# A change to a kernel

A Trainium2 kernel in raw Bass. Each change is traced through the code before it is run; then its result is given, and at the end why.

## The inputs

From the reference program:

~~~python
kernel_name = 'mk_lm_tower_d4_tok_ids768_r4_a88902'
~~~

The reference program's inputs, by name, type and shape:

~~~text
x: int32 [16, 128]
L0_tok_token_emb_table: float32 [119547, 192]
L0_tok_token_type_emb_table: float32 [2, 192]
L0_tok_full_position_emb_table: float32 [128, 192]
L0_attn_Wq: float32 [192, 192]
L0_attn_bq: float32 [192]
L0_attn_Wk: float32 [192, 192]
L0_attn_bk: float32 [192]
L0_attn_Wv: float32 [192, 192]
L0_attn_bv: float32 [192]
L0_ffn_router_w: float32 [16, 192]
L0_ffn_w1: float32 [192, 3072]
L0_ffn_w2: float32 [3072, 192]
L1_attn_norm_w: float32 [192]
L1_attn_norm_b: float32 [192]
L1_attn_in_w: float32 [768, 192]
L1_attn_conv_w: float32 [384, 4]
L1_attn_conv_b: float32 [384]
L1_attn_xproj_w: float32 [44, 384]
L1_attn_dt_w: float32 [384, 12]
L1_attn_dt_b: float32 [384]
L1_attn_A_log: float32 [384, 16]
L1_attn_D: float32 [384]
L1_attn_out_w: float32 [192, 384]
L1_ffn_Wr: float32 [8, 192]
L1_ffn_W1: float32 [8, 768, 192]
L1_ffn_b1: float32 [8, 768]
L1_ffn_W2: float32 [8, 192, 768]
L1_ffn_b2: float32 [8, 192]
L1_ffn_sW1: float32 [768, 192]
L1_ffn_sb1: float32 [768]
L1_ffn_sW2: float32 [192, 768]
L1_ffn_sb2: float32 [192]
L2_attn_w_qkv: float32 [576, 192]
L2_attn_b_qkv: float32 [576]
L2_attn_w_proj: float32 [192, 192]
L2_attn_b_proj: float32 [192]
L2_ffn_P: float32 [8, 192, 16]
L2_ffn_C: float32 [8, 64, 16]
L2_ffn_W1: float32 [8, 64, 16, 32]
L2_ffn_b1: float32 [8, 64, 32]
L2_ffn_W2: float32 [8, 64, 32, 16]
L2_ffn_b2: float32 [8, 64, 16]
L2_ffn_G1: float32 [128, 64]
L2_ffn_g1b: float32 [64]
L2_ffn_G2: float32 [64, 192]
L2_ffn_g2b: float32 [192]
L3_attn_w_qkv: float32 [192, 2304]
L3_attn_scale: float32 [12]
L3_attn_w_out: float32 [768, 192]
L3_attn_b_out: float32 [192]
L3_ffn_switch_w: float32 [192, 8]
L3_ffn_switch_b: float32 [8]
L3_ffn_w1: float32 [8, 192, 768]
L3_ffn_b1: float32 [8, 768]
L3_ffn_w2: float32 [8, 768, 192]
L3_ffn_b2: float32 [8, 192]
~~~

## The kernel

This version passes the check below. Parts that the changes do not touch are left out, as marked.

~~~python
from contextlib import ExitStack
import concourse.bass as bass
from concourse import mybir
# ... lines 4 to 9 stand in the diff
ACT = mybir.ActivationFunctionType
AX = mybir.AxisListType
P = 128
NB = 16
D = 192
DC = 96
NG = 4
GS = NB // NG
GT = GS * P
T = NB * P
LN_EPS = 1e-5
BIG = 3.0e38
RND = 1.5 * 2.0 ** 23
LN2_HI, LN2_LO = 0.693359375, -2.12194440e-4
class Chain:
    def __init__(self, eng, sem):
        self.eng, self.sem, self.base, self.n = eng, sem, 0, 0
    def round(self, i, per_round, before=0):
        assert self.n == before
        self.base, self.n = before + i * per_round, 0
        self.per_round = per_round
    def end_round(self, before=0):
        assert self.n == self.per_round, self.n
        self.n = before
    def after(self, rounds):
        self.base, self.n = rounds * self.per_round, 0
    def step(self, ins):
        self.n += 1
        ins.then_inc(self.sem, 1)
        self.eng.wait_ge(self.sem, self.base + self.n)
class Stage:
    def __init__(self, nc, name):
        self.nc, self.name, self.ctx, self.sems = nc, name, ExitStack(), []
    def __enter__(self):
        self.ctx.__enter__()
        return self
    def __exit__(self, *a):
        self.ctx.__exit__(*a)
# ... lines 48 to 50 left out
    def sb(self, name, shape, dt=F32):
        return self.ctx.enter_context(self.nc.sbuf_tensor(f"{self.name}_{name}", shape, dt))
    def psum(self, name, shape, dt=F32):
        return self.ctx.enter_context(self.nc.psum_tensor(f"{self.name}_{name}", shape, dt))
    def sem(self, name):
        self.sems.append(self.nc.alloc_semaphore(f"{self.name}_{name}"))
        return self.sems[-1]
    def block(self):
        return self.ctx.enter_context(self.nc.Block())
def along(ap, axis, shape):
    return ap.unsqueeze(axis).to_broadcast(shape)
def embed_stage(nc, m, a):
    with Stage(nc, "emb") as s:
        ids = s.sb("ids", [P, NB], I32)
# ... lines 65 to 84 left out
        def _(pool):
            pool.wait_ge(ids_in, 16)
            for b in range(NB):
                nc.gpsimd.indirect_dma_start(
                    m.h[:, b, :], None, a["table"],
                    bass.IndirectOffsetOnAxis(ap=ids[:, b:b + 1], axis=0)).then_inc(rows_in, 16)
# ... lines 91 to 96 left out
        def _(v):
# ... lines 98 to 100 left out
            nc.vector.tensor_scalar(sep[:], ids_f[:], 102.0, None, ALU.is_equal).then_inc(sep_ready, 1)
            v.wait_ge(seg_ready, 1)
            for t in range(2):
                c.step(nc.vector.tensor_scalar(seg_is[:, t, :], counts[:, 0:NB], float(t), None, ALU.is_equal))
            v.wait_ge(rows_in, 16 * NB)
            v.wait_ge(consts_in, 80)
            c.step(nc.vector.tensor_tensor(m.h[:], m.h[:], along(pos[:], 1, [P, NB, D]), ALU.add))
# ... lines 108 to 119 left out
def exp_steps(nc, c, x, n, p, bits):
# ... lines 121 to 130 left out
def norm_stage(nc, m, a, name, src=None, router=None, n_routes=0, affine=None, want_xn=False, add_src=False):
    src = m.h if src is None else src
    with Stage(nc, name) as s:
# ... lines 134 to 145 left out
        if affine is not None:
            gain = s.sb("gain", [P, D])
            shift = s.sb("shift", [P, D])
# ... lines 149 to 159 left out
        def _(sp):
            if router is not None:
                sp.dma_start(wr[:], a[router]).then_inc(w_in, 16)
            if affine is not None:
                sp.dma_start(gain[:], a[affine[0]]).then_inc(w_in, 16)
                sp.dma_start(shift[:], a[affine[1]]).then_inc(w_in, 16)
# ... lines 166 to 228 left out
        def _(act):
            act.wait_ge(var_ready, 1)
            nc.scalar.activation(std[:], var[:], ACT.Sqrt).then_inc(std_ready, 1)
            with act.Fori(0, NG // 2) as i:
                for k in range(2):
# ... lines 234 to 237 left out
                    nc.scalar.activation(cols[k][:], turned[k][0:DC], ACT.Copy).then_inc(cols_ready[k], 1)
                if router is not None:
                    for k in range(2):
                        g = 2 * i + k
                        act.wait_ge(cols_routed[k], i + 1)
                        nc.scalar.activation(
                            m.logits[:, bass.ds(g * GS, GS), 0:n_routes],
                            route_ps[k][:, 0:GS * n_routes].rearrange("p (t e) -> p t e", e=n_routes),
                            ACT.Copy).then_inc(logits_kept[k], 1)
        @block.gpsimd
        def _(pool):
            with pool.Fori(0, NG // 2) as i:
                for k in range(2):
                    g = 2 * i + k
                    if want_xn:
                        pool.wait_ge(rows_ready[k], i + 1)
                        nc.gpsimd.tensor_copy(m.xn[:, bass.ds(g * GS, GS), :], rows[k][:]).then_inc(rows_kept[k], 1)
                    pool.wait_ge(cols_ready[k], i + 1)
                    nc.gpsimd.tensor_copy(m.xt[:, :, bass.ds(g * GT, GT)], cols[k][:]).then_inc(cols_kept[k], 1)
# ... lines 257 to 264 left out
def gate_stage(nc, m, a, name, E, top, tie, soft_first, bias=None, keep_probs=False, keep_rank=False):
    with Stage(nc, name) as s:
# ... lines 267 to 271 left out
        whole, part, bits = s.sb("whole", [P, NB, E]), s.sb("part", [P, NB, E]), s.sb("bits", [P, NB, E], I32)
        work = s.sb("work", [P, 2, NB, E, E])
        tie_sb = s.sb("tie", [P, E, E])
        bias_sb = s.sb("bias", [P, E])
# ... lines 276 to 279 left out
        def _(sp):
            sp.dma_start(tie_sb[:], a[tie]).then_inc(tie_in, 16)
            if bias:
                sp.dma_start(bias_sb[:], a[bias]).then_inc(tie_in, 16)
# ... lines 284 to 312 left out
def experts_stage(nc, m, a, name, tiles, func, w1, w2):
    E, NT = len(tiles), sum(tiles)
    NUP = 3
    assert NT % NUP == 0
    with Stage(nc, name) as s:
# ... lines 318 to 324 left out
        cleared = s.sem("cleared")
# ... lines 326 to 329 left out
        def _(sp):
# ... lines 331 to 333 left out
            sp.dma_start(place, fresh).then_inc(cleared, 16)
            sp.wait_ge(cleared, 16)
        @block.gpsimd
        def _(pool):
            with pool.Fori(0, NG) as g:
                pool.wait_ge(up_ready, g * NT)
                nc.gpsimd.tensor_copy(xg[:], m.xt[:, :, bass.ds(g * GT, GT)]).then_inc(xg_ready, 1)
# ... lines 341 to 367 left out
        def _(act):
            act.wait_ge(w_in, 32)
            act.sem_inc(h_ready, NUP)
# ... lines 371 to 395 left out
def grouped_stage(nc, m, a):
    with Stage(nc, "gr") as s:
# ... lines 398 to 443 left out
        back = [s.sem(f"back{b}") for b in range(NB)]
# ... lines 445 to 448 left out
        def _(sp):
# ... lines 450 to 466 left out
            for b in range(NB):
                sp.dma_start(brought[:, b], o_rows[b]).then_inc(back[b], 16)
        @block.gpsimd
        def _(pool):
# ... lines 471 to 475 left out
            for x in xs:
                nc.gpsimd.memset(x[DC:KX], 1.0).then_inc(cleared, 1)
            pool.wait_ge(cleared, 2)
# ... lines 479 to 490 left out
            for i in range(NT3):
# ... lines 492 to 496 left out
                nc.gpsimd.tensor_copy(w1c[i % 2].rearrange("k c f p -> k (c f p)"),
                                      w1[:, bass.ds(e, 1), :].rearrange("k a c -> k (a c)")).then_inc(w1_ready, 1)
# ... lines 499 to 503 left out
                nc.gpsimd.tensor_copy(w2c[i % 2][:].rearrange("p f d -> p (f d)"),
                                      w2[:, bass.ds(e, 1), :].rearrange("p a c -> p (a c)")).then_inc(w2_ready, 1)
# ... lines 506 to 508 left out
        def _(pe):
# ... lines 510 to 529 left out
            def turn(i):
# ... lines 531 to 557 left out
            pe.wait_ge(split, 1)
            flat = [x[:].rearrange("p e t -> p (e t)") for x in (picked_bf, ahead)]
# ... lines 560 to 585 left out
        def _(act):
# ... lines 587 to 597 left out
            for i in range(NT3):
                if i >= 2:
                    act.wait_ge(dn_ready, i - 1)
                for half, (f0, f1) in enumerate(((0, 4), (4, F3))):
                    act.wait_ge(up_ready, 2 * i + half + 1)
                    nc.scalar.activation(ht[i % 2][:, f0:f1, :].rearrange("p f t -> p (f t)"),
                                         up[i % 2 * 2 + half][:, 0:(f1 - f0) * P], ACT.Relu).then_inc(h_ready, 1)
# ... lines 605 to 607 left out
        def _(v):
# ... lines 609 to 611 left out
            def flat(x):
                return x.rearrange("p e t -> p (e t)")
# ... lines 614 to 622 left out
            v.sem_inc(split, 1)
# ... lines 624 to 632 left out
            for k in range(2):
# ... lines 634 to 637 left out
                v.sem_inc(placed, 1)
# ... lines 639 to 642 left out
            v.sem_inc(tiles_known, 1)
# ... lines 644 to 666 left out
            v.wait_ge(cleared, 2)
# ... lines 668 to 676 left out
            for b in range(NB):
                v.wait_ge(back[b], 16)
# ... lines 679 to 683 left out
H0, HD0 = 12, 16
HG, HJ = 3, 4
def retention_stage(nc, m, a, scratch):
    with Stage(nc, "ret") as s:
# ... lines 688 to 705 left out
        back = s.sb("back", [P, NB, D])
        q_ps, k_ps, kv_ps = (s.psum(n, [P, 512]) for n in ("q_ps", "k_ps", "kv_ps"))
        sc = s.psum("sc", [P, HJ, 512])
        o_ps = s.psum("o_ps", [P, 512])
        w_in, xs_ready, proj_ready = s.sem("w_in"), s.sem("xs_ready"), s.sem("proj_ready")
        qkv_ready, sc_ready, ret_ready = s.sem("qkv_ready"), s.sem("sc_ready"), s.sem("ret_ready")
# ... lines 712 to 717 left out
        def _(sp):
# ... lines 719 to 721 left out
            with sp.Fori(0, NB) as b:
                sp.wait_ge(normed, b + 1)
                sp.dma_start(scratch[bass.ds(b, 1)].rearrange("b h s d -> s (b h) d"), o[:]).then_inc(stored, 16)
# ... lines 725 to 728 left out
        def _(pool):
            with pool.Fori(0, NB) as b:
                pool.wait_ge(proj_ready, b)
                nc.gpsimd.tensor_copy(xs[:], m.xt[:, :, bass.ds(b * P, P)]).then_inc(xs_ready, 1)
        @block.tensor
        def _(pe):
# ... lines 735 to 747 left out
            def scores(b):
                pe.wait_ge(qkv_ready, b + 1)
                pe.wait_ge(ret_ready, b)
                for g in range(HG):
                    for j in range(HJ):
                        at = slice(32 * j, 32 * j + HD0)
                        last = nc.tensor.matmul(sc[:, j, g * P:(g + 1) * P], k[at, g, :], q[at, g, :],
                                                start=True, stop=True)
                last.then_inc(sc_ready, 1)
# ... lines 757 to 789 left out
        def _(v):
            c = Chain(v, dve)
            v.wait_ge(w_in, 16 * 8)
            def biased(b, par):
# ... lines 794 to 797 left out
                nc.vector.tensor_tensor(kv[par][:], kv_ps[:, 0:2 * D], bkv[:], ALU.add).then_inc(qkv_ready, 1)
            def sequence(b, par, more=True):
                c.round(b, 9)
                v.wait_ge(sc_ready, b + 1)
# ... lines 802 to 811 left out
                heads = [P, H0, HD0]
                c.step(nc.vector.tensor_tensor(o[:], o_ps[:, 0:D].rearrange("p (h d) -> p h d", d=HD0),
                                               kv[par][:, 0:D].rearrange("p (h d) -> p h d", d=HD0), ALU.add))
                nc.vector.tensor_reduce(rs[:], o[:], AX.X, ALU.add).then_inc(rs_ready, 1)
# ... lines 816 to 818 left out
                nc.vector.tensor_reduce(rsq[:], sq[:], AX.X, ALU.add).then_inc(rsq_ready, 1)
# ... lines 820 to 824 left out
                nc.vector.tensor_tensor(o[:], o[:], along(rs[:], 2, heads), ALU.mult).then_inc(normed, 1)
# ... lines 826 to 839 left out
def switch_stage(nc, m, a):
    with Stage(nc, "sw") as s:
# ... lines 842 to 916 left out
        def _(pe):
# ... lines 918 to 927 left out
            def turn(e):
# ... lines 929 to 967 left out
        def _(act):
            act.wait_ge(turned, 1)
            nc.scalar.activation(p_col[:], col_ps[0:NB, 0:P], ACT.Copy).then_inc(copied, 1)
# ... lines 971 to 980 left out
        def _(v):
            c = Chain(v, dve)
            full, flat = [P, NB, E7], [P, NB, D]
# ... lines 984 to 1040 left out
HT = SM // ET
# ... lines 1042 to 1048 left out
NBLK = SM // EB
# ... lines 1050 to 1053 left out
        self.eng, self.sem, self.n = eng, sem, 0
# ... lines 1055 to 1060 left out
    def step(self, ins):
        self.need(self.mark(ins))
# ... lines 1063 to 1078 left out
def codes_stage(nc, m, a):
    with Stage(nc, "cod") as s:
# ... lines 1081 to 1144 left out
        def _(pe):
# ... lines 1146 to 1198 left out
            def unit(g, k, j):
# ... lines 1200 to 1207 left out
                half, code = f // NBLK, f % NBLK
                nc.tensor.matmul(gate[u % BANKS][:], sel_g[:, code, :], wt[g % 2][:, 2 * sub + half, :],
                                 start=True, stop=True).then_inc(gate_ready, 1)
            def down(step):
                g, k = step // STEPS, step % STEPS
                half = k // HT
# ... lines 1214 to 1244 left out
            for g in range(NG):
                for k in range(STEPS):
# ... lines 1247 to 1251 left out
                    if g + 1 < NG:
                        turn = prep_turn(g + 1)
# ... lines 1254 to 1276 left out
        def _(act):
# ... lines 1278 to 1306 left out
            def keep_comb(n):
# ... lines 1308 to 1310 left out
                nc.scalar.activation(comb_t[:, n % 2, :], comb[:], ACT.Copy).then_inc(comb_kept, 1)
            def unit(g, k, j):
# ... lines 1313 to 1317 left out
                nc.scalar.activation(hp[step % HOLD][:, j, :], up[u % BANKS][:], ACT.Gelu_apprx_tanh,
                                     bias=b1[:, sub * HT + f:sub * HT + f + 1]).then_inc(h_ready, 1)
# ... lines 1320 to 1346 left out
            for g in range(NG):
                for k in range(STEPS):
# ... lines 1349 to 1355 left out
                    if g + 1 < NG:
                        turn = prep_turn(g + 1)
                        if 5 <= k < 7:
                            keep(turn + Z_AT + k - 5, z_half(k - 5), misc[:])
                        if k == 7:
                            act.wait_ge(misc_kept, turn + Z_AT + 2)
# ... lines 1362 to 1381 left out
        def _(v):
            own = Own(v, dve)
            full = [P, SS, SM]
            maxed, cleared, found, chosen, inverted = ([0] * GS for _ in range(5))
            def rest_z(g):
# ... lines 1387 to 1389 left out
                nc.vector.tensor_tensor(z_rest, z, z_part[0][:], ALU.subtract).then_inc(z_rest_ready, 1)
            def low_z(g):
                v.wait_ge(z_mid, g + 1)
                nc.vector.tensor_tensor(z_part[2][:], z_rest, z_part[1][:], ALU.subtract).then_inc(z_low, 1)
# ... lines 1394 to 1397 left out
            def shift(g, t):
# ... lines 1399 to 1401 left out
                nc.vector.tensor_tensor(ex[:, cols, :], lg[:, cols, :], along(best[:, cols, 0], 2, full),
                                        ALU.subtract).then_inc(shifted, 1)
# ... lines 1404 to 1409 left out
            def weights(g, t):
                own.need(found[t])
                v.wait_ge(exped, g + 1)
                cols = tile_cols(t)
                chosen[t] = own.mark(nc.vector.scalar_tensor_tensor(ex[:, cols, :], lg[:, cols, :], -0.99 * BIG,
                                                                    ex[:, cols, :], ALU.is_lt, ALU.mult))
# ... lines 1416 to 1425 left out
            def rest_w(g, t):
                v.wait_ge(w_high, GS * g + t + 1)
                nc.vector.tensor_tensor(by_block(t), by_block(t), part_of(0, t), ALU.subtract).then_inc(w_rest, 1)
            def low_w(g, t):
                v.wait_ge(w_mid, GS * g + t + 1)
                nc.vector.tensor_tensor(part_of(2, t), by_block(t), part_of(1, t), ALU.subtract).then_inc(w_low, 1)
# ... lines 1432 to 1446 left out
            nc.vector.tensor_tensor(w1_part[2], w1, w1_part[1], ALU.subtract).then_inc(w1_split, 1)
# ... lines 1448 to 1469 left out
            nc.vector.tensor_tensor(b2_part[2][:], b2, b2_part[1][:], ALU.subtract).then_inc(b2_ready, 1)
# ... lines 1471 to 1531 left out
def mamba_stage(nc, m, a):
    NIT = ROUNDS_M * DS
    with Stage(nc, "mam") as s:
# ... lines 1535 to 1759 left out
        def _(act):
            def keep_pre(c, bank, ready, kept, n):
                act.wait_ge(ready, n + 1)
                nc.scalar.activation(u_pre[:, c, :, PAD:PAD + P], by_seq(bank), ACT.Copy).then_inc(kept, 1)
            def keep_u(r, c, bank, ready, kept, n):
                act.wait_ge(ready, n + 1)
                nc.scalar.activation(u[r % 2][:, c, :], bank, ACT.Silu, bias=conv_b[:, c:c + 1]).then_inc(kept, 1)
            def keep_dbl(r, bank, ready, kept, n):
                act.wait_ge(ready, n + 1)
                nc.scalar.activation(dbl[:], bank, ACT.Copy).then_inc(dbl_kept, 1)
                nc.scalar.activation(c_part[r % 2][:], bank[0:CP, :], ACT.Copy).then_inc(kept, 1)
            def keep_dt(r, c, bank, ready, kept, n):
                act.wait_ge(ready, n + 1)
                nc.scalar.activation(delta[r % 2][:, c, :], bank, ACT.Relu, bias=dt_b[:, c:c + 1])
                nc.scalar.activation(soft[:, c, :], bank, ACT.Abs, bias=dt_b[:, c:c + 1]).then_inc(kept, 1)
            def mid_c(r):
# ... lines 1776 to 1779 left out
                nc.scalar.activation(c_part[r % 2][rows, :], c_rest[rows, :], ACT.Copy).then_inc(c_mid_ready, 1)
            def exp_of_soft(r):
                nc.scalar.activation(soft, soft, ACT.Exp, scale=-1.0).then_inc(exp_soft, 1)
            def log_of_soft(r):
                act.wait_ge(exp_soft, r + 1)
                nc.scalar.activation(soft, soft, ACT.Ln, bias=1.0).then_inc(soft_ready, 1)
# ... lines 1786 to 1788 left out
            def decays(it, c):
# ... lines 1790 to 1792 left out
                if n == 0:
                    act.wait_ge(cleared, MC * r + c + 1)
                    act.wait_ge(delta_ready, r + 1)
                nc.scalar.activation(live(da[:, c, :], r % 2), live(delta[r % 2][:, c, :], r % 2), ACT.Exp,
                                     scale=decay[:, c, n:n + 1]).then_inc(exp_ready, 1)
# ... lines 1798 to 1840 left out
        def _(v):
# ... lines 1842 to 1853 left out
            def weight(it):
# ... lines 1855 to 1857 left out
                nc.vector.tensor_tensor(x[:], x[:], along(c_ps[:], 1, [P, MC, MT]), ALU.mult).then_inc(weighted, 1)
# ... lines 1859 to 1870 left out
            for c in range(MC):
                clear(c, 0).then_inc(cleared, 1)
            for r in range(ROUNDS_M):
                for n in range(DS):
# ... lines 1875 to 1877 left out
                    if n == DS - 1 and r + 1 < ROUNDS_M:
                        v.wait_ge(scanned, MC * (it + 1))
                        for c in range(MC):
                            clear(c, 1 - r % 2).then_inc(cleared, 1)
# ... lines 1882 to 1894 left out
HP = H3 // 2
# ... lines 1896 to 1900 left out
def attention_stage(nc, m, a):
    BH = 3
    with Stage(nc, "att") as s:
# ... lines 1904 to 1908 left out
        scale = s.sb("scale", [P, HP])
# ... lines 1910 to 1916 left out
        down = [s.sb(f"down{i}", [P, H3]) for i in range(2)]
# ... lines 1918 to 1935 left out
        heads = [P, H3, P]
# ... lines 1937 to 1942 left out
        def _(pool):
            def logits(b):
# ... lines 1945 to 1948 left out
                nc.gpsimd.tensor_tensor(x, along(se[b % NRING][:], 1, heads), cut, ALU.subtract).then_inc(summed, 1)
# ... lines 1950 to 1959 left out
        def _(pe):
            def scores(b):
                at = slice(b * P, (b + 1) * P)
                if b >= 2:
                    pe.wait_ge(pt_copied, b - 2)
                    pe.wait_ge(ot_copied, b - 2)
                pe.wait_ge(dots_ready, b)
                for n, w in enumerate((wq, wk)):
                    for i in range(HP):
                        for c in range(2):
                            last = nc.tensor.matmul(wide[:, 2 * n + i // BH, (i % BH) * P:(i % BH + 1) * P],
                                                    w[:, c, i * P:(i + 1) * P], m.xt[:, c, at],
                                                    start=(c == 0), stop=(c == 1))
                last.then_inc(q_ready, 1)
                pe.wait_ge(v_copied, b)
                for n in range(2):
                    for c in range(2):
                        last = nc.tensor.matmul(narrow[:, n, 0:BH * P], m.xt[:, c, at],
                                                wv[:, c, n * BH * P:(n + 1) * BH * P], start=(c == 0), stop=(c == 1))
                last.then_inc(v_ready, 1)
                pe.wait_ge(qk_copied, b + 1)
                for n in range(4):
                    nc.tensor.matmul(wide[:, n, 0:BH * P], m.ident[:], diag[:].rearrange("p i t -> p (i t)"),
                                     start=True, stop=False)
                for i in range(HP):
                    for j in range(2):
                        rows = slice(HD3 * j, HD3 * (j + 1))
                        nc.tensor.matmul(wide[:, 2 * j + i // BH, (i % BH) * P:(i % BH + 1) * P],
                                         q[rows, i, :], k_sb[rows, i, :], start=False, stop=(i % BH == BH - 1))
                for i in range(HP):
                    last = nc.tensor.matmul(se_ps[:, 0:P], q[:, i, :], k_sb[:, i, :], start=(i == 0), stop=(i == HP - 1))
                last.then_inc(sc_ready, 1)
# ... lines 1992 to 2021 left out
        def _(act):
            def front(b):
                act.wait_ge(q_ready, b + 1)
                for i in range(HP):
                    nc.scalar.activation(q[:, i, :], wide[:, i // BH, (i % BH) * P:(i % BH + 1) * P], ACT.Copy,
                                         scale=scale[:, i:i + 1])
                nc.scalar.activation(k_sb[:].rearrange("p (n i) t -> p n (i t)", n=2), wide[:, 2:4, 0:BH * P],
                                     ACT.Copy).then_inc(qk_copied, 1)
                act.wait_ge(v_ready, b + 1)
                nc.scalar.activation(val[b % NRING][:].rearrange("p (n t) -> p n t", n=2), narrow[:, :, 0:BH * P],
                                     ACT.Copy).then_inc(v_copied, 1)
                act.wait_ge(sc_ready, b + 1)
                if b >= NRING:
                    act.wait_ge(lifted, b - NRING + 1)
                nc.scalar.activation(se[b % NRING][:], se_ps[:, 0:P], ACT.Copy, scale=-1.0 / H3)
                nc.scalar.activation(neg[b % NRING][:].rearrange("p (n i) t -> p n (i t)", n=4), wide[:, :, 0:BH * P],
                                     ACT.Copy).then_inc(dots_ready, 1)
            def softmax(b):
                x = probs[b % 2]
                act.wait_ge(lifted, b + 1)
                for n in range(H3):
                    last = nc.scalar.activation(x[:, n, :], x[:, n, :], ACT.Exp, bias=down[b % 2][:, n:n + 1],
                                                accum_out=total[b % 2][:, n:n + 1])
                last.then_inc(exped, 1)
                act.wait_ge(parted, b + 1)
                for n in range(H3):
                    last = nc.scalar.activation(x[:, n, :], x[:, n, :], ACT.Copy, scale=part[b % 2][:, n:n + 1])
                last.then_inc(probs_ready, 1)
            def back(b):
                act.wait_ge(pt_ready, b + 1)
                nc.scalar.activation(pt[:].rearrange("p (n i) t -> p n (i t)", n=4), wide[:, :, 0:BH * P], ACT.Copy)\
                    .then_inc(pt_copied, 1)
                act.wait_ge(ot_ready, b + 1)
                nc.scalar.activation(ot[:].rearrange("p (n i) t -> p n (i t)", n=2), narrow[:, :, 0:BH * P],
                                     ACT.Copy).then_inc(ot_copied, 1)
                act.wait_ge(out_ready, b + 1)
                act.wait_ge(out_added, b)
                nc.scalar.activation(out_row[:], out_ps[:, 0:D], ACT.Copy).then_inc(out_kept, 1)
# ... lines 2060 to 2069 left out
        def _(v):
# ... lines 2071 to 2081 left out
            nc.vector.tensor_scalar(scale[:], scale[:], -1.0, None, ALU.mult).then_inc(turned_sign, 1)
            nc.vector.tensor_tensor(m.h[:], m.h[:], along(bo[:], 1, [P, NB, D]), ALU.add).then_inc(bo_added, 1)
            for b in range(NB):
# ... lines 2085 to 2088 left out
                for r in range(ROUNDS):
                    v.sem_inc(apart, 1)
# ... lines 2091 to 2095 left out
                    v.sem_inc(apart, 1)
# ... lines 2097 to 2110 left out
QEPS, QMAX = 1.1920929e-07, 127.0
# ... lines 2112 to 2129 left out
def quant_weights_stage(nc, m, a, z):
    with Stage(nc, "qw") as s:
# ... lines 2132 to 2143 left out
        w_in, x_maxed, x_shared, w_ready, wt_ready, dg_ready, row_ready, dve, wt_kept, row_kept = (
            s.sem(n) for n in ("w_in x_maxed x_shared w_ready wt_ready dg_ready row_ready dve wt_kept row_kept").split())
# ... lines 2146 to 2151 left out
        def _(pool):
            pool.wait_ge(x_maxed, 1)
            nc.gpsimd.partition_all_reduce(x_all[:], x_max[:], P, bass.bass_isa.ReduceOp.max).then_inc(x_shared, 1)
# ... lines 2155 to 2168 left out
        def _(act):
            act.wait_ge(wt_ready, 1)
            for c in range(2):
                last = nc.scalar.activation(z.wt[:, c, :], wt_ps[c][0:DC, :], ACT.Copy)
            last.then_inc(wt_kept, 1)
            act.wait_ge(row_ready, 1)
            nc.scalar.activation(z.w_row[:].rearrange("p (n t) -> p n t", n=2), row_ps[:, :, 0:4 * DC], ACT.Copy)\
                .then_inc(row_kept, 1)
        @block.vector
        def _(v):
            c = Chain(v, dve)
            nc.vector.tensor_reduce(x_max[:], m.xn[:], AX.XY, ALU.max, apply_absolute_value=True).then_inc(x_maxed, 1)
            v.wait_ge(w_in, 32)
            c.step(nc.vector.tensor_reduce(w_max[:], w[:], AX.X, ALU.max, apply_absolute_value=True))
            scale_steps(nc, c, w_scale[:], w_inv[:], w_max[:])
            full = [DC, WC, D]
            c.step(nc.vector.tensor_tensor(w[:], w[:], along(w_inv[:], 2, full), ALU.mult))
            quant_steps(nc, c, w_int[:], w[:], None, work[:])
            v.sem_inc(w_ready, 1)
# ... lines 2188 to 2197 left out
            c.step(nc.vector.tensor_scalar(z.bias_row[:], b_row[:], RND, -RND, ALU.add, ALU.add))
def quant_qkv_stage(nc, m, a, z):
    N = NQ8 // 2
    with Stage(nc, "qq") as s:
# ... lines 2202 to 2209 left out
        maxed, shared, dve, dve2 = (s.sem(n) for n in "maxed shared dve dve2".split())
        taken = [s.sem(f"taken{i}") for i in range(2)]
# ... lines 2212 to 2217 left out
        def _(pool):
            with pool.Fori(0, NB // 2) as i:
                for k in range(2):
                    pool.wait_ge(turned[k], i)
                    nc.gpsimd.tensor_copy(x_tile[k][:], z.x_int[:, bass.ds(2 * i + k, 1), :]
                                          .rearrange("p a d -> p (a d)")).then_inc(taken[k], 1)
            pool.wait_ge(maxed, 1)
            nc.gpsimd.partition_all_reduce(all_max2[:], all_max[:], P, bass.bass_isa.ReduceOp.max).then_inc(shared, 1)
        @block.tensor
        def _(pe):
            with pe.Fori(0, NB // 2) as i:
                for k in range(2):
                    pe.wait_ge(taken[k], i + 1)
# ... lines 2231 to 2244 left out
        def _(act):
            with act.Fori(0, NB // 2) as i:
                for k in range(2):
                    act.wait_ge(turned[k], i + 1)
                    act.wait_ge(acc_ready[k], i)
                    nc.scalar.activation(xt[k][:].rearrange("p c t -> p (c t)"), t_ps[k][0:DC, 0:2 * P], ACT.Copy)\
                        .then_inc(copied[k], 1)
        @block.vector
        def _(v):
            c = Chain(v, dve)
            with v.Fori(0, NB // 2) as i:
                c.round(i, 4)
                for k in range(2):
                    t = 2 * i + k
                    v.wait_ge(acc_ready[k], i + 1)
                    row = z.qkv[:, bass.ds(t, 1), :].rearrange("p a n -> p (a n)")
                    c.step(nc.vector.tensor_tensor(row.rearrange("p (a n) -> p a n", a=2), acc[k][:, :, 0:N],
                                                   z.bias_row[:].rearrange("p (a n) -> p a n", a=2), ALU.add))
                    v.sem_inc(summed[k], 1)
                    c.step(nc.vector.tensor_tensor(real[k][:], row, z.acc_row[:], ALU.mult))
                    nc.vector.tensor_reduce(tile_max[:, bass.ds(t, 1)], real[k][:], AX.X, ALU.max,
                                            apply_absolute_value=True).then_inc(dve2, 1)
                c.end_round()
            v.wait_ge(dve2, NB)
            c.after(NB // 2)
            nc.vector.tensor_reduce(all_max[:], tile_max[:], AX.X, ALU.max).then_inc(maxed, 1)
            v.wait_ge(shared, 1)
            scale_steps(nc, c, z.s_qkv[:], inv[:], all_max2[:])
            c.step(nc.vector.tensor_scalar(z.requant_row[:], z.acc_row[:], inv[:, 0:1], None, ALU.mult))
            c.step(nc.vector.tensor_tensor(z.x0[:], z.s_qkv[:], z.s_qkv[:], ALU.mult))
            c.step(nc.vector.tensor_scalar(z.x0[:], z.x0[:], HD0 ** -0.5, None, ALU.mult))
            c.step(nc.vector.reciprocal(z.neg_x0[:], z.x0[:]))
            c.step(nc.vector.tensor_scalar(z.x0[:], z.neg_x0[:], RND, -RND, ALU.add, ALU.add))
            c.step(nc.vector.tensor_tensor(inv[:], z.x0[:], z.neg_x0[:], ALU.is_lt))
            c.step(nc.vector.tensor_tensor(z.neg_x0[:], z.x0[:], inv[:], ALU.add))
            c.step(nc.vector.tensor_scalar(z.x0[:], z.neg_x0[:], -1.0, None, ALU.mult))
            c.step(nc.vector.tensor_scalar(z.x0_15[:], z.x0[:], 15.0, None, ALU.mult))
# ... lines 2282 to 2311 stand in the diff
        @block.tensor
        def _(pe):
            def scores(b):
                pe.wait_ge(taken, b + 1)
                pe.wait_ge(qkt_copied, b)
                for n in range(2):
                    for g in range(HG):
                        at = (n * HG + g) * P
                        last = nc.tensor.transpose(t_ps[:, at:at + P], qk8[:, n, g].rearrange("p j d -> p (j d)"),
                                                   m.bf_ident[:])
                last.then_inc(qkt_ready, 1)
                pe.wait_ge(qkt_copied, b + 1)
                pe.wait_ge(x_ready, b)
                for g in range(HG):
                    for j in range(HJ):
                        rows = slice(32 * j, 32 * j + HD0)
# ... lines 2328 to 2334 stand in the diff
                    last = nc.tensor.transpose(smt_ps[:, n // 6, (n % 6) * P:(n % 6 + 1) * P], sm[:, n, :],
                                               m.bf_ident[:])
                last.then_inc(smt_ready, 1)
                pe.wait_ge(smt_copied, b + 1)
                pe.wait_ge(ctx_kept, b)
                for g in range(HG):
# ... lines 2341 to 2423 stand in the diff
                c.step(nc.vector.tensor_scalar(cand[:], fac[:], RND, -RND, ALU.add, ALU.add))
# ... lines 2425 to 2445 stand in the diff
        work = s.sb("work", [P, NB, D])
        b_row = s.sb("b_row", [P, D])
        out_row, inv_row, b_int = (s.sb(n, [P, D]) for n in ("out_row", "inv_row", "b_int"))
        c_max, c_all, s_ctx, inv_ctx, ns, s_pre = (s.sb(n, [P, 1]) for n in
                                                   ("c_max", "c_all", "s_ctx", "inv_ctx", "ns", "s_pre"))
        c_tile = [s.sb(f"c_tile{i}", [P, D], BF16) for i in range(2)]
        ct = [s.sb(f"ct{i}", [DC, 2, P], BF16) for i in range(2)]
        part = [s.sb(f"part{i}", [P, D]) for i in range(2)]
        t_ps = [s.psum(f"t_ps{i}", [P, 1024], BF16) for i in range(2)]
        acc = [s.psum(f"acc{i}", [P, 512]) for i in range(2)]
        w_in, maxed, shared, c8_ready, dve = (s.sem(n) for n in "w_in maxed shared c8_ready dve".split())
        taken = [s.sem(f"taken{i}") for i in range(2)]
        turned = [s.sem(f"turned{i}") for i in range(2)]
        copied = [s.sem(f"copied{i}") for i in range(2)]
        acc_ready = [s.sem(f"acc_ready{i}") for i in range(2)]
        summed = [s.sem(f"summed{i}") for i in range(2)]
        block = s.block()
        @block.sync
        def _(sp):
            sp.dma_start(b_row[:], a["Q_bp"]).then_inc(w_in, 16)
        @block.gpsimd
        def _(pool):
            pool.wait_ge(maxed, 1)
            nc.gpsimd.partition_all_reduce(c_all[:], c_max[:], P, bass.bass_isa.ReduceOp.max).then_inc(shared, 1)
            pool.wait_ge(c8_ready, 1)
            with pool.Fori(0, NB // 2) as i:
                for k in range(2):
                    pool.wait_ge(turned[k], i)
                    nc.gpsimd.tensor_copy(c_tile[k][:], c8[:, bass.ds(2 * i + k, 1), :]
                                          .rearrange("p a d -> p (a d)")).then_inc(taken[k], 1)
        @block.tensor
        def _(pe):
            with pe.Fori(0, NB // 2) as i:
                for k in range(2):
                    pe.wait_ge(taken[k], i + 1)
# ... lines 2481 to 2493 left out
        def _(act):
            with act.Fori(0, NB // 2) as i:
                for k in range(2):
                    act.wait_ge(turned[k], i + 1)
                    act.wait_ge(acc_ready[k], i)
                    nc.scalar.activation(ct[k][:].rearrange("p c t -> p (c t)"), t_ps[k][0:DC, 0:2 * P], ACT.Copy)\
                        .then_inc(copied[k], 1)
        @block.vector
        def _(v):
            c = Chain(v, dve)
            c.step(nc.vector.tensor_reduce(c_max[:], z.ctx[:], AX.XY, ALU.max, apply_absolute_value=True))
# ... lines 2505 to 2509 left out
            quant_steps(nc, c, c8[:], z.ctx[:], ns[:, 0:1], work[:])
            v.sem_inc(c8_ready, 1)
# ... lines 2512 to 2515 left out
            c.step(nc.vector.tensor_scalar(b_int[:], b_row[:], RND, -RND, ALU.add, ALU.add))
            done = c.n
            with v.Fori(0, NB // 2) as i:
                for k in range(2):
# ... lines 2520 to 2523 left out
                    v.sem_inc(summed[k], 1)
                    nc.vector.tensor_tensor(part[k][:], part[k][:], out_row[:], ALU.mult).then_inc(dve, 1)
                    v.wait_ge(dve, at + 2)
                    row = m.h[:, bass.ds(2 * i + k, 1), :].rearrange("p a d -> p (a d)")
                    nc.vector.tensor_tensor(row, row, part[k][:], ALU.add)
def s_l2attn(nc, m, a):
    norm_stage(nc, m, a, "n4", want_xn=True)
    with Stage(nc, "quant") as s:
# ... lines 2532 to 2535 left out
        z.acc_row, z.bias_row, z.requant_row = (s.sb(n, [P, NQ8]) for n in ("acc_row", "bias_row", "requant_row"))
        z.qkv = s.sb("qkv", [P, NB, NQ8])
        z.ctx = s.sb("ctx", [P, NB, D])
        z.s_qkv, z.x0, z.neg_x0, z.x0_15, z.half, z.inv_x0 = (
            s.sb(n, [P, 1]) for n in ("s_qkv", "x0", "neg_x0", "x0_15", "half", "inv_x0"))
# ... lines 2541 to 2544 left out
def consts():
    import numpy as np
    i = np.arange(P)
    c = {
# ... lines 2549 to 2552 left out
        "mean_w": np.full((P, P), 1.0 / (P * HD0), np.float32),
# ... lines 2554 to 2588 left out
def layout(x):
# ... lines 2590 to 2594 left out
    def heads(w):
# ... lines 2596 to 2610 left out
    def halves(w):
        return w.T.reshape(2, DC, -1).transpose(1, 0, 2)
# ... lines 2613 to 2741 left out
~~~

## The check

Each version is built for the chip and then run in the instruction-level simulator with its race detector on. The run must end, and the outputs must be finite and agree with the reference within bounds. A version can fail by a data race, a semaphore race, a deadlock, NaN or inf, wrong values, a read of memory that it has not written, or a refusal by the build. The simulator fills memory that was never written with NaN and refuses most reads of bytes that still belong to an earlier tile. The race detector takes semaphore waits and drains, with what follows from them, as order. Queue order serves between TensorE's matmuls and transposes, except in the row-tile case below; on another engine it does not order a compute instruction's write after an earlier compute instruction's read, whatever the distance. It also counts as data races, when nothing orders them, two engines on one PSUM bank and 32-partition quadrant, reads included; two matmuls from different row tiles of one tiling mode into one bank and quadrant; and two Pool instructions in which different Q7 cores both read or both write the same 16 partitions, the cores being counted from each operand's start partition. A wait on an engine's compute instruction covers its earlier compute instructions. Most reads of SBUF or PSUM bytes last written under another tensor's name are refused, padding included.

## Change 1, to the kernel above

~~~diff
--- before.py
+++ after.py
@@ -4,6 +4,7 @@
 F32 = mybir.dt.float32
 BF16 = mybir.dt.bfloat16
 I32 = mybir.dt.int32
+U32 = mybir.dt.uint32
 I16 = mybir.dt.int16
 BF16_ONE = 0x3F80
 ALU = mybir.AluOpType
@@ -2282,30 +2283,39 @@
             c.step(nc.vector.tensor_scalar(z.half[:], z.neg_x0[:], 0.5, None, ALU.mult))
             c.step(nc.vector.reciprocal(z.inv_x0[:], z.x0[:]))
             c.step(nc.vector.tensor_scalar(z.inv_x0[:], z.inv_x0[:], 1.0 - 2.0 ** -22, None, ALU.mult))
+TOP_EXP = float(2 ** 15) * (1.0 - 2.0 ** -21)
 def quant_heads_stage(nc, m, a, z):
     NH, W = H0, HG * P
     with Stage(nc, "qh") as s:
         scaled = s.sb("scaled", [P, NQ8])
         qk8 = s.sb("qk8", [P, 2, HG, HJ, 2 * HD0], BF16)
-        v8 = [s.sb(f"v8{i}", [P, D], BF16) for i in range(2)]
+        v8 = [s.sb(f"v8{i}", [P, D], BF16) for i in range(4)]
         qkt = s.sb("qkt", [P, 2, HG, P], BF16)
-        x = s.sb("x", [P, NH, P])
-        h1 = s.sb("h1", [P, NH, P])
-        h2 = s.sb("h2", [P, NH, P])
-        bits = s.sb("bits", [P, NH, P], I32)
+        x = [s.sb(f"x{i}", [P, NH, P]) for i in range(2)]
+        low2, low16 = s.sb("low2", [P, NH, P]), s.sb("low16", [P, NH, P])
+        quot, turn = s.sb("quot", [P, NH, P]), s.sb("turn", [P, NH, P])
+        power = s.sb("power", [P, NH, P], I32)
+        whole = s.sb("whole", [P, NH, P], U32)
         sm = s.sb("sm", [P, NH, P], BF16)
         smt = s.sb("smt", [P, NH, P], BF16)
+        down = [s.sb(f"down{i}", [P, NH]) for i in range(2)]
         mx, esum, fac, cand, ok = (s.sb(n, [P, NH]) for n in ("mx", "esum", "fac", "cand", "ok"))
+        shift = s.sb("shift", [P, 1])
         t_ps = s.psum("t_ps", [P, 1024], BF16)
         sc = s.psum("sc", [P, HJ, 512])
         smt_ps = s.psum("smt_ps", [P, 2, 1024], BF16)
         ctx_ps = s.psum("ctx_ps", [P, 512])
-        names = ("cleared taken qkt_ready qkt_copied sc_ready x_ready sm_ready smt_ready smt_copied "
-                 "ctx_ready ctx_kept dve").split()
-        (cleared, taken, qkt_ready, qkt_copied, sc_ready, x_ready, sm_ready, smt_ready, smt_copied,
-         ctx_ready, ctx_kept, dve) = (s.sem(n) for n in names)
+        names = ("cleared taken qkt_ready qkt_copied sc_ready max_ready x_ready clipped scaled_ready "
+                 "rest_ready halved floored sm_ready smt_ready smt_copied ctx_ready ctx_kept dve").split()
+        (cleared, taken, qkt_ready, qkt_copied, sc_ready, max_ready, x_ready, clipped, scaled_ready,
+         rest_ready, halved, floored, sm_ready, smt_ready, smt_copied, ctx_ready, ctx_kept, dve) = (
+             s.sem(n) for n in names)
         block = s.block()
         heads = [P, NH, P]
+        def flat(t):
+            return t[:].rearrange("p n t -> p (n t)")
+        def by_bank(t):
+            return t.rearrange("p (j g) t -> p j g t", j=HJ)
         @block.gpsimd
         def _(pool):
             nc.gpsimd.memset(qk8[:], 0.0).then_inc(cleared, 1)
@@ -2328,7 +2338,7 @@
                         last = nc.tensor.matmul(sc[:, j, g * P:(g + 1) * P], qkt[rows, 0, g, :], qkt[rows, 1, g, :],
                                                 start=True, stop=True)
                 last.then_inc(sc_ready, 1)
-            def contexts(b, par):
+            def contexts(b):
                 pe.wait_ge(sm_ready, b + 1)
                 pe.wait_ge(smt_copied, b)
                 for n in range(NH):
@@ -2341,83 +2351,112 @@
                     for j in range(HJ):
                         h = HJ * g + j
                         last = nc.tensor.matmul(ctx_ps[:, h * HD0:(h + 1) * HD0], smt[:, j * HG + g, :],
-                                                v8[par][:, h * HD0:(h + 1) * HD0], start=True, stop=True)
+                                                v8[b % 4][:, h * HD0:(h + 1) * HD0], start=True, stop=True)
                 last.then_inc(ctx_ready, 1)
-            scores(0)
-            with pe.Fori(0, NB // 2 - 1) as i:
-                for par in range(2):
-                    scores(2 * i + par + 1)
-                    contexts(2 * i + par, par)
-            scores(NB - 1)
-            contexts(NB - 2, 0)
-            contexts(NB - 1, 1)
+            for b in range(2):
+                scores(b)
+            for b in range(NB):
+                if b + 2 < NB:
+                    scores(b + 2)
+                contexts(b)
         @block.scalar
         def _(act):
-            def front(b):
+            def turn_qk(b):
                 act.wait_ge(qkt_ready, b + 1)
                 act.wait_ge(sc_ready, b)
                 nc.scalar.activation(qkt[:].rearrange("p n g t -> p (n g t)"), t_ps[:, 0:2 * W], ACT.Copy)\
                     .then_inc(qkt_copied, 1)
-            def back(b):
+            def lower(b):
+                act.wait_ge(max_ready, b + 1)
+                if b >= 2:
+                    act.wait_ge(floored, b - 1)
+                for n in range(NH):
+                    j, g = n // HG, n % HG
+                    last = nc.scalar.activation(x[b % 2][:, n, :], sc[:, j, g * P:(g + 1) * P], ACT.Identity,
+                                                bias=down[b % 2][:, n:n + 1])
+                last.then_inc(x_ready, 1)
+            def quotients(b):
+                act.wait_ge(clipped, b + 1)
+                nc.scalar.activation(flat(quot), flat(x[b % 2]), ACT.Identity, bias=shift[:, 0:1],
+                                     scale=z.inv_x0[:, 0:1]).then_inc(scaled_ready, 1)
+            def halves(b):
+                act.wait_ge(rest_ready, b + 1)
+                nc.scalar.activation(flat(x[b % 2]), flat(x[b % 2]), ACT.Identity, bias=z.neg_x0[:, 0:1], scale=0.5)\
+                    .then_inc(halved, 1)
+            def weights(b):
+                act.wait_ge(floored, b + 1)
+                act.wait_ge(smt_ready, b)
+                nc.scalar.activation(flat(sm), flat(whole), ACT.Copy).then_inc(sm_ready, 1)
+            def turn_weights(b):
                 act.wait_ge(smt_ready, b + 1)
                 act.wait_ge(ctx_ready, b)
                 nc.scalar.activation(smt[:].rearrange("p (n k) t -> p n (k t)", n=2), smt_ps[:, :, 0:6 * P], ACT.Copy)\
                     .then_inc(smt_copied, 1)
+            def keep_context(b):
                 act.wait_ge(ctx_ready, b + 1)
-                nc.scalar.activation(z.ctx[:, bass.ds(b, 1), :].rearrange("p a d -> p (a d)"), ctx_ps[:, 0:D],
-                                     ACT.Copy).then_inc(ctx_kept, 1)
-            front(0)
-            with act.Fori(0, NB - 1) as b:
-                front(b + 1)
-                back(b)
-            back(NB - 1)
+                nc.scalar.activation(z.ctx[:, b, :], ctx_ps[:, 0:D], ACT.Copy).then_inc(ctx_kept, 1)
+            turn_qk(0)
+            lower(0)
+            turn_qk(1)
+            for b in range(NB):
+                quotients(b)
+                if b + 1 < NB:
+                    lower(b + 1)
+                halves(b)
+                if b:
+                    turn_weights(b - 1)
+                if b + 2 < NB:
+                    turn_qk(b + 2)
+                if b:
+                    keep_context(b - 1)
+                weights(b)
+            turn_weights(NB - 1)
+            keep_context(NB - 1)
         @block.vector
         def _(v):
             c = Chain(v, dve)
-            v.wait_ge(cleared, 1)
-            def to_8_bits(b, par, first=False):
-                row = z.qkv[:, bass.ds(b, 1), :].rearrange("p a n -> p (a n)")
-                c.step(nc.vector.tensor_tensor(scaled[:], row, z.requant_row[:], ALU.mult))
+            def to_8_bits(b):
+                c.step(nc.vector.tensor_tensor(scaled[:], z.qkv[:, b, :], z.requant_row[:], ALU.mult))
                 c.step(nc.vector.tensor_scalar(scaled[:], scaled[:], RND, RND + QMAX, ALU.add, ALU.min))
-                if not first:
+                if b:
                     v.wait_ge(qkt_ready, b)
-                    v.wait_ge(ctx_ready, b - 1)
+                if b >= 4:
+                    v.wait_ge(ctx_ready, b - 3)
                 for n in range(2):
                     nc.vector.tensor_scalar(
                         qk8[:, n, :, :, 0:HD0],
                         scaled[:, n * D:(n + 1) * D].rearrange("p (g j d) -> p g j d", g=HG, j=HJ),
                         RND - QMAX - 1.0, -RND, ALU.max, ALU.add)
-                nc.vector.tensor_scalar(v8[par][:], scaled[:, 2 * D:3 * D], RND - QMAX - 1.0, -RND, ALU.max, ALU.add)\
+                nc.vector.tensor_scalar(v8[b % 4][:], scaled[:, 2 * D:3 * D], RND - QMAX - 1.0, -RND, ALU.max, ALU.add)\
                     .then_inc(taken, 1)
-            def softmax(b, par, more=True):
-                c.round(b, 27, before=2)
+                v.wait_ge(taken, b + 1)
+            def maxima(b):
                 v.wait_ge(sc_ready, b + 1)
                 scores = sc[:, :, 0:W].rearrange("p j (g t) -> p j g t", t=P)
-                def by_bank(t):
-                    return t.rearrange("p (j g) t -> p j g t", j=HJ)
                 c.step(nc.vector.tensor_reduce(mx[:].rearrange("p (j g) -> p j g", j=HJ), scores, AX.X, ALU.max))
-                c.step(nc.vector.tensor_tensor(
-                    by_bank(x[:]), scores,
-                    mx[:].rearrange("p (j g) -> p j g", j=HJ).unsqueeze(3).to_broadcast([P, HJ, HG, P]),
-                    ALU.subtract))
-                v.sem_inc(x_ready, 1)
-                if more:
-                    to_8_bits(b + 1, 1 - par)
-                fx, f1, f2, fb = (t[:].rearrange("p n t -> p (n t)") for t in (x, h1, h2, bits))
-                nc.vector.tensor_scalar(f2, fx, -7.5, 16.0 * RND, ALU.add, ALU.add)
-                c.step(nc.vector.tensor_scalar(f1, fx, -0.5, 2.0 * RND, ALU.add, ALU.add))
-                c.step(nc.vector.scalar_tensor_tensor(f1, f1, 0.5, fx, ALU.mult, ALU.add))
-                c.step(nc.vector.scalar_tensor_tensor(fx, f2, -1.0 / 16, f1, ALU.mult, ALU.add))
-                c.step(nc.vector.tensor_scalar(fx, fx, z.x0_15[:, 0:1], None, ALU.max))
-                c.step(nc.vector.tensor_scalar(f1, fx, z.half[:, 0:1], z.inv_x0[:, 0:1], ALU.add, ALU.mult))
-                c.step(nc.vector.tensor_scalar(f1, f1, RND, -RND, ALU.add, ALU.add))
-                c.step(nc.vector.scalar_tensor_tensor(fx, f1, z.neg_x0[:, 0:1], fx, ALU.mult, ALU.add))
-                nc.vector.tensor_scalar(fb, f1, -float(1 << 23), float((127 + 15) << 23), ALU.mult, ALU.add)
-                c.step(nc.vector.tensor_scalar(fx, fx, 0.5, z.neg_x0[:, 0:1], ALU.mult, ALU.add))
-                c.step(nc.vector.tensor_scalar(f1, f1, 0.0, -(2.0 ** -21), ALU.is_equal, ALU.mult))
-                c.step(nc.vector.scalar_tensor_tensor(fx, f1, 1.0, fx, ALU.add, ALU.mult))
-                c.step(nc.vector.tensor_tensor(fx, fx, fb.bitcast(F32), ALU.mult))
-                c.step(nc.vector.tensor_reduce(esum[:], x[:], AX.X, ALU.add))
+                nc.vector.tensor_scalar(down[b % 2][:], mx[:], -1.0, None, ALU.mult).then_inc(max_ready, 1)
+                v.wait_ge(max_ready, b + 1)
+            def clip(b):
+                v.wait_ge(x_ready, b + 1)
+                fx = flat(x[b % 2])
+                c.step(nc.vector.tensor_scalar(flat(low16), fx, -7.5, 16.0 * RND, ALU.add, ALU.add))
+                c.step(nc.vector.tensor_scalar(flat(low2), fx, -0.5, 2.0 * RND, ALU.add, ALU.add))
+                c.step(nc.vector.scalar_tensor_tensor(flat(turn), flat(low2), 0.5, fx, ALU.mult, ALU.add))
+                c.step(nc.vector.scalar_tensor_tensor(fx, flat(low16), -1.0 / 16, flat(turn), ALU.mult, ALU.add))
+                nc.vector.tensor_scalar(fx, fx, z.x0_15[:, 0:1], None, ALU.max).then_inc(clipped, 1)
+            def rest(b):
+                v.wait_ge(scaled_ready, b + 1)
+                fx = flat(x[b % 2])
+                c.step(nc.vector.tensor_scalar(flat(quot), flat(quot), RND, -RND, ALU.add, ALU.add))
+                nc.vector.scalar_tensor_tensor(fx, flat(quot), z.neg_x0[:, 0:1], fx, ALU.mult, ALU.add)\
+                    .then_inc(rest_ready, 1)
+                c.step(nc.vector.tensor_scalar(flat(power), flat(quot), -float(1 << 23), float((127 + 15) << 23),
+                                               ALU.mult, ALU.add))
+            def floors(b):
+                v.wait_ge(halved, b + 1)
+                fx = flat(x[b % 2])
+                c.step(nc.vector.scalar_tensor_tensor(fx, flat(power).bitcast(F32), TOP_EXP, fx, ALU.min, ALU.mult))
+                c.step(nc.vector.tensor_reduce(esum[:], x[b % 2][:], AX.X, ALU.add))
                 c.step(nc.vector.tensor_scalar(esum[:], esum[:], 2.0 ** 31, None, ALU.min))
                 c.step(nc.vector.reciprocal(fac[:], esum[:]))
                 c.step(nc.vector.tensor_scalar(fac[:], fac[:], 2.0 ** 31, None, ALU.mult))
@@ -2425,21 +2464,25 @@
                 c.step(nc.vector.tensor_tensor(ok[:], cand[:], esum[:], ALU.mult))
                 c.step(nc.vector.tensor_scalar(ok[:], ok[:], 2.0 ** 31, -1.0, ALU.is_gt, ALU.mult))
                 c.step(nc.vector.tensor_tensor(fac[:], cand[:], ok[:], ALU.add))
-                c.step(nc.vector.tensor_tensor(x[:], x[:], along(fac[:], 2, heads), ALU.mult))
-                c.step(nc.vector.tensor_scalar(f1, fx, 2.0 ** -24, RND, ALU.mult, ALU.add))
-                c.step(nc.vector.tensor_scalar(f1, f1, -RND, None, ALU.add))
-                c.step(nc.vector.scalar_tensor_tensor(f2, fx, 2.0 ** -24, f1, ALU.mult, ALU.is_lt))
-                v.wait_ge(smt_ready, b)
-                nc.vector.tensor_tensor(sm[:].rearrange("p n t -> p (n t)"), f1, f2, ALU.subtract)\
-                    .then_inc(sm_ready, 1)
-                if more:
-                    c.end_round(before=2)
-            to_8_bits(0, 0, first=True)
-            with v.Fori(0, NB // 2 - 1) as i:
-                for par in range(2):
-                    softmax(2 * i + par, par)
-            softmax(NB - 2, 0)
-            softmax(NB - 1, 1, more=False)
+                if b:
+                    v.wait_ge(sm_ready, b)
+                c.step(nc.vector.tensor_tensor(whole[:], x[b % 2][:], along(fac[:], 2, heads), ALU.mult))
+                nc.vector.tensor_scalar(flat(whole), flat(whole), 24, None, ALU.logical_shift_right)\
+                    .then_inc(floored, 1)
+                v.wait_ge(floored, b + 1)
+            v.wait_ge(cleared, 1)
+            c.step(nc.vector.tensor_tensor(shift[:], z.half[:], z.inv_x0[:], ALU.mult))
+            for b in range(2):
+                to_8_bits(b)
+            maxima(0)
+            for b in range(NB):
+                clip(b)
+                if b + 1 < NB:
+                    maxima(b + 1)
+                rest(b)
+                if b + 2 < NB:
+                    to_8_bits(b + 2)
+                floors(b)
 def quant_out_stage(nc, m, a, z):
     with Stage(nc, "qo") as s:
         c8 = s.sb("c8", [P, NB, D], BF16)
~~~

### Trace

1. The hunks in order.
 - Hunk 1 adds the name `U32`.
 - Hunk 2 adds `TOP_EXP`, makes `v8` four-deep and `x` and `down` two-deep, and replaces `h1`, `h2`, `bits` by `low2`, `low16`, `quot`, `turn`, `power` and `whole` (U32). It adds `shift` and seven semaphores. PSUM tensors are unchanged.
 - Hunk 3 drops `par` from `contexts`.
 - Hunk 4 unrolls the PE order with `scores` two ahead, moves five elementwise passes to ScalarE, and restructures the Vector program into `to_8_bits`, `maxima`, `clip`, `rest` and `floors`.
 - Hunk 5 replaces the closing floor by a U32 write and a shift by 24.

2. Space. One [P,12,128] 4-byte tile takes 6144 B. Eight now stand where four stood, so growth is 24576 B plus 2 × 384 B of `v8` and some [P,12] tiles. The stage's own tiles come to about 61 KiB. The sizes of `m` and some of `z` are left out, so no total can be formed. PSUM takes 1+4+2+1 = 8 banks, as before.

3. Can the pipeline start?
 - Vector: `to_8_bits(0)` gives taken=1. PE `scores(0)` transposes, giving qkt_ready=1. ACT `turn_qk(0)` needs qkt_ready 1 and sc_ready 0, and gives qkt_copied=1. PE matmuls need x_ready 0, giving sc_ready=1.
 - `to_8_bits(1)` needs qkt_ready 1. `maxima(0)` needs sc_ready 1, giving max_ready=1, and `lower(0)` gives x_ready=1.
 - `turn_qk(1)` needs qkt_ready 2, which PE `scores(1)` supplies after taken 2 and qkt_copied 1. Its matmuls need x_ready 1, so sc_ready=2.

4. Trip 0.
 - Vector `clip(0)` gives clipped=1 and `maxima(1)` needs sc_ready 2. ACT `quotients(0)` gives scaled_ready=1, and `lower(1)` needs max_ready 2. `rest(0)` gives rest_ready=1 and `halves(0)` gives halved=1.
 - `to_8_bits(2)` needs qkt_ready 2 and gives taken=3. PE `scores(2)` transposes. `turn_qk(2)` needs sc_ready 2. `floors(0)` gives floored=1 and `weights(0)` gives sm_ready=1.
 - PE then enters `contexts(0)`, transposes, and stops at smt_copied 1.

5. Trips 1 and 2, where a cycle is likeliest.
 - `maxima(2)` needs sc_ready 3, from `scores(2)`, which stands before `contexts(0)`. `lower(2)` needs floored 1, which is there.
 - `halves(1)` follows `rest(1)`, then `turn_weights(0)` frees PE. PE `scores(3)` needs taken 4 from `to_8_bits(3)`, whose waits are qkt_ready 3 only. `turn_qk(3)`, `keep_context(0)` and `weights(1)` (smt_ready 1) proceed.
 - Trip 2: `maxima(3)` needs `scores(3)`, whose matmuls need qkt_copied 4 and x_ready 3, both from trip 1. `contexts(1)` needs ctx_kept 1, from trip 1. `to_8_bits(4)` needs ctx_ready 1. The pattern repeats with every source a trip earlier or above on its queue.

6. Last trip. At b=15 there is no `lower`, `turn_qk` or `to_8_bits`. `keep_context(14)` precedes `weights(15)`, so `contexts(15)` gets sm_ready 16 and ctx_kept 15. The tail `turn_weights(15)` gives smt_copied 16. No hang was found.

7. Does `lower(b)` overwrite `x[b % 2]` under a reader? The last readers are the reduce and the `whole` product of `floors(b-2)`. `act.wait_ge(floored, b - 1)` is that call's increment, and both readers precede it as chained steps. `down[b % 2]` is rewritten by `maxima(b)` after sc_ready b+1, which PE gives only after x_ready b, so `lower(b-2)` is done.

8. `quot` and in-place `x`. `quotients(b)` waits for clipped b+1, issued after `rest(b-1)`, whose last reader of `quot` is a `c.step`. The Vector write of `x` in `rest` follows scaled_ready, `halves` follows rest_ready, and `floors` follows halved. The `power` step runs beside `halves`, but touches only `quot` and `power`.

9. `v8`, `qk8`, `scaled`. For b=4 slot 0 was read by `contexts(0)`, and `v.wait_ge(ctx_ready, b - 3)` is 1, exactly that. `qk8` waits for qkt_ready b. `scaled` is rewritten only after `v.wait_ge(taken, b + 1)`, which covers the two earlier `qk8` instructions as well.

10. `whole` and `sm`. `floors(b)` writes `whole` after sm_ready b, so `weights(b-1)` has read it. `weights(b)` writes `sm` after smt_ready b, so the earlier transposes are done.

11. PSUM banks. Are `sc`'s four banks shared by two engines at once? The Vector reduce is a chained step before max_ready, on which `lower(b)` waits; PE rewrites `sc` only after x_ready. `t_ps`, `smt_ps` and `ctx_ps` keep qkt_copied, smt_copied and ctx_kept. Matmuls of row tile 32j still go to bank j only.

12. Arithmetic of the subtraction and quotient.
 - `lower` computes sc + (-mx), index n = 4 banks × 3, `n // HG, n % HG`, matching `(j g)`. This is one rounding, as before.
 - `quot` is x·inv + half·inv in place of (x+half)·inv. At x = k·x0 it is about (k−0.5)(1−2^-22), below the half for k=1 since the reciprocal's error is smaller than the margin. For other k, picking k or k−1 yields the same product: remainder x0 at k−1 gives |x0|/2·2^(16−k), remainder 0 at k gives |x0|·2^(15−k).
 - At x=0 it is −0.5+2^-23, which rounds to 0.

13. `TOP_EXP`. `power` bitcast is 2^(15−q); the min bites only for q=0 and gives 2^15(1−2^-21), representable in fp32. The old form multiplied x by (1−2^-21) and then by a power of two, so the roundings coincide. `halves` computes 0.5x + neg_x0; halving is exact.

14. The floor. x·fac stays at about 2^31, below 2^32, so U32 holds it where I32 might not. Products from 2^23 up are already integers in fp32, so a rounding or truncating conversion cannot cross a multiple of 2^24. Shift by 24 yields at most 128, exact in bf16.

15. Is the shift legal? Input and output are both U32 and the immediate is the Python integer 24. The Trainium skill's page "DVE: scalar operands, raw-bit mode, write accounting and state across instructions" says logical shifts are exact on the 32-bit lane with a raw immediate. How the builder encodes 24 is not printed; the integer form is the fitting one.

16. ScalarE operands. `bias` and, in `quotients`, `scale` are [P,1] fp32 slices, which the affine accepts per partition. `shift` is a chained step before the first clipped, and `z.inv_x0` comes from the earlier stage. `flat(whole)` is a U32 SBUF read converted on load. No GpSimd access to PSUM is added.

17. Chain counts. `c` never calls `round`, so base is 0 and n grows to 1 + 16·19 = 305, matched by as many increments of `dve`. All other increments sit on one engine each, and waits are on cumulative counts.

18. Weighing. No order gap, cycle or value change was found. The riskiest new access is ScalarE's rewrite of `x[b % 2]` two trips on, closed by `act.wait_ge(floored, b - 1)`. What remains open is the unseen SBUF total and the integer shift's encoding. The forecast is that the version passes.

Verdict before the run: it passes the check (chance of passing: 84 in 100).

### Result

The version passed the check. It also gave the right result on a Trainium2 chip.

## Why change 1 passed

A near version deadlocked:

~~~text
DeadlockException: Deadlock detected!
simulate(): machine quiescent with 7 timeline(s) still parked — deadlock:
  Core 0: PE waits for ACT, ACT waits for PE.
  The program has branches, so an instruction said to be still to come may never run.
  Core 0: PE is stuck at I-11359 (EventSemaphore, just before kernel.py:2353): qh_smt_copied (Sem114) is 0 and must be >= 1. ACT I-12145 (Activation, kernel.py:2393) would add 1, but comes 3 instructions after I-12141, where ACT is stuck; 15 more instructions would add to it.
[cut]
~~~

From that version to this one:

~~~diff
--- before.py
+++ after.py
@@ -2388,9 +2388,10 @@
                 act.wait_ge(smt_ready, b)
                 nc.scalar.activation(flat(sm), flat(whole), ACT.Copy).then_inc(sm_ready, 1)
-            def back(b):
+            def turn_weights(b):
                 act.wait_ge(smt_ready, b + 1)
                 act.wait_ge(ctx_ready, b)
                 nc.scalar.activation(smt[:].rearrange("p (n k) t -> p n (k t)", n=2), smt_ps[:, :, 0:6 * P], ACT.Copy)\
                     .then_inc(smt_copied, 1)
+            def keep_context(b):
                 act.wait_ge(ctx_ready, b + 1)
                 nc.scalar.activation(z.ctx[:, b, :], ctx_ps[:, 0:D], ACT.Copy).then_inc(ctx_kept, 1)
@@ -2403,10 +2404,13 @@
                     lower(b + 1)
                 halves(b)
+                if b:
+                    turn_weights(b - 1)
                 if b + 2 < NB:
                     turn_qk(b + 2)
                 if b:
-                    back(b - 1)
+                    keep_context(b - 1)
                 weights(b)
-            back(NB - 1)
+            turn_weights(NB - 1)
+            keep_context(NB - 1)
         @block.vector
         def _(v):
~~~

The easiest place to break was ScalarE's order against TensorE's. TensorE runs `scores(b + 2)` then `contexts(b)`, so `scores(3)` stands behind `contexts(0)`. That call stops at its third wait, `pe.wait_ge(smt_copied, b + 1)`, which needs 1.

In trip 1 ScalarE issues `turn_weights(b - 1)` before `turn_qk(b + 2)`. `turn_weights(0)` needs smt_ready 1 and ctx_ready 0, both already met, and raises smt_copied to 1. TensorE can then reach the transposes of `scores(3)`, whose qkt_ready 4 releases `turn_qk(3)`.

The near version put `turn_qk(b + 2)` before `back(b - 1)`. ScalarE therefore waited for qkt_ready 4 while TensorE waited for smt_copied 1. The message shows this: TensorE is stuck with qh_smt_copied at 0, and the ScalarE activation I-12145 that would add 1 comes 3 instructions after I-12141, where ScalarE is stuck. That I-12141 belongs to `turn_qk(3)` is likely, as the message does not name its semaphore.

The deciding rule comes from the code: an increment must not stand behind a wait, on its own queue, that needs this increment first. `keep_context(0)` may follow `turn_qk(3)`, since `contexts(1)`, which waits for ctx_kept 1, comes after `scores(3)`.

The trace in hindsight. The forecast was right. Step 5 decided it with "then `turn_weights(0)` frees PE", and its counts for trips 1 and 2 hold on recount. Step 18, however, ranked the rewrite of `x[b % 2]` as riskiest, not this order.

Step 1 is false twice. "It adds `shift` and seven semaphores": the list grows from 12 to 18, so six. "moves five elementwise passes to ScalarE": there are four, `lower`, `quotients`, `halves` and `weights`.

Step 17's 19 chained steps a trip and 305 in all are right. Step 2 left the SBUF total open because of left-out lines, and step 15 rested on a guess about how 24 is encoded; the result settles both. Step 12 assumed the reciprocal's error is below the margin; the run agrees with the reference within bounds but does not measure that error.

To carry over. When a software pipeline is unrolled so that one engine issues work two rounds ahead, write both engines' queues out for the first full trip and check that no increment stands behind a wait that needs it. Here the order of the smt_copied increment decides: the whole of `back(b - 1)` ahead of `turn_qk(b + 2)` would break this cycle too, and the split only lets `turn_qk(b + 2)` go before the wait for ctx_ready b.
